# A change to a kernel

A Trainium2 kernel in raw Bass. Each change is traced through the code before it is run; then its result is given, and at the end why.

## The inputs

From the reference program:

~~~python
kernel_name = 'mk_seq_postln_d1_jaxref_r8_59e7ca'
~~~

The reference program's inputs, by name, type and shape:

~~~text
L0_attn_x: float32 [32, 256, 128]
L0_attn_W_in: float32 [512, 128]
L0_attn_conv_w: float32 [256, 1, 4]
L0_attn_conv_b: float32 [256]
L0_attn_W_x: float32 [33, 256]
L0_attn_A_log: float32 [256, 16]
L0_attn_D_param: float32 [256]
L0_attn_W_dt: float32 [256, 1]
L0_attn_b_dt: float32 [256]
L0_attn_W_out: float32 [128, 256]
L0_ffn_w1_w: float32 [512, 128]
L0_ffn_w1_s: float32 [512]
L0_ffn_w2_w: float32 [512, 128]
L0_ffn_w2_s: float32 [512]
L0_ffn_h1_w: float32 [512, 512]
L0_ffn_h1_s: float32 [512]
L0_ffn_h2_w: float32 [512, 512]
L0_ffn_h2_s: float32 [512]
L0_ffn_w3_w: float32 [128, 512]
L0_ffn_w3_s: float32 [128]
~~~

## The kernel

This version passes the check below. Parts that the changes do not touch are left out, as marked.

~~~python
from contextlib import ExitStack
import numpy as np
import concourse.bass as bass
from concourse import mybir
F32 = mybir.dt.float32
ALU = mybir.AluOpType
ACT = mybir.ActivationFunctionType
P = 128
SEQS, SEQ, DM = 32, 256, 128
DI, NS, TAPS = 256, 16, 4
NC = DI // P
HID = 512
NH = HID // P
TB = 512
NT = TB // P
PER = TB // SEQ
NB = SEQS * SEQ // TB
SN, SD = 8, 16
NG = NS // SN
GT = 4
GROUPS = NG * DI // SD // GT
TILES = GROUPS * GT
STEPS = TILES // 2
HALF = STEPS // NC
PARITIES = 2
LOADS = NC * PARITIES
SLOTS = 3
DA_RING = 8
H_PAIRS = 4
P_PAIRS = 4
AHEAD = 6
EPS = 1e-5
CW, CB, DP, WD, BD = 0, 4, 5, 6, 7
CHP = 8
def states_of(k):
    return (0, 0, 1, 1, 1, 1, 0, 0)[k]
def build(nc, xT, xtok, win, wx, chp, alog, cwrow, sel, wout, w1, w2, h1, h2, w3, scales, w3s, ident_in, out):
    with ExitStack() as ctx:
        def sb(name, shape, dt=F32):
            return ctx.enter_context(nc.sbuf_tensor(name, shape, dt))
        def ps(name, shape):
            return ctx.enter_context(nc.psum_tensor(name, shape, F32))
        def sem(name):
            return ctx.enter_context(nc.semaphore(name))
        win_sb = sb("win_sb", [P, 2 * DI])
# ... lines 46 to 54 left out
        sc_sb = sb("sc_sb", [P, 4, NH])
        negA = sb("negA", [P, TILES])
        sel_sb = sb("sel_sb", [P, PARITIES, 2 * SD])
        diagD = sb("diagD", [P, NC, P])
        ident = sb("ident", [P, P])
        mhalf, eps = sb("mhalf", [P, NT]), sb("eps", [P, NT])
        xT_sb = sb("xT_sb", [P, TB])
        xtok_sb = sb("xtok_sb", [P, NT, DM])
        conv = sb("conv", [P, NC, TB])
        xs = sb("xs", [P, 2, NC, TB])
# ... lines 65 to 67 left out
        dts = sb("dts", [P, NC, TB])
        xds = sb("xds", [P, NC, TB])
        brep = sb("brep", [P, NG, TB])
        crep = sb("crep", [P, 2, NG, TB])
        dtr = sb("dtr", [P, SLOTS, GT, TB])
        xdr = sb("xdr", [P, SLOTS, GT, TB])
        dA = sb("dA", [P, DA_RING, TB])
# ... lines 75 to 90 left out
        scr_rows = nc.dram_tensor("scr_rows", [2, 2 * NS, TB], F32, kind="Internal").ap()
        scr_dt = nc.dram_tensor("scr_dt", [2, NC, PARITIES, SD, GT, TB], F32, kind="Internal").ap()
        scr_xd = nc.dram_tensor("scr_xd", [2, NC, PARITIES, SD, GT, TB], F32, kind="Internal").ap()
        U = [ps(f"U{i}", [P, TB]) for i in range(2)]
        X = ps("X", [P, TB])
        Y = [ps(f"Y{c}", [P, TB]) for c in range(NC)]
        G = [ps(f"G{i}", [P, TB]) for i in range(3)]
        s_win, s_chp, s_ident, s_wx, s_weights = (sem("s_win"), sem("s_chp"), sem("s_ident"), sem("s_wx"),
                                                  sem("s_weights"))
        s_alog, s_cw, s_wc1, s_sel, s_diag = sem("s_alog"), sem("s_cw"), sem("s_wc1"), sem("s_sel"), sem("s_diag")
        s_zero, s_aexp, s_aneg, s_w3s = sem("s_zero"), sem("s_aexp"), sem("s_aneg"), sem("s_w3s")
        s_pre0, s_soft0 = sem("s_pre0"), sem("s_soft0")
        s_dt0, s_xd0 = sem("s_dt0"), sem("s_xd0")
        s_xT, s_xtok = sem("s_xT"), sem("s_xtok")
        s_ip, s_conv0, s_tap, s_c1, s_xs = sem("s_ip"), sem("s_conv0"), sem("s_tap"), sem("s_c1"), sem("s_xs")
        s_conv1 = sem("s_conv1")
        s_z, s_zc, s_zs = sem("s_z"), sem("s_zc"), sem("s_zs")
        s_pr, s_rows, s_store = sem("s_pr"), sem("s_rows"), sem("s_store")
        s_b = [sem(f"s_b{g}") for g in range(NG)]
        s_c = [[sem(f"s_c{par}{g}") for g in range(NG)] for par in range(2)]
        s_dtb, s_pre, s_soft, s_dt, s_xd = sem("s_dtb"), sem("s_pre"), sem("s_soft"), sem("s_dt"), sem("s_xd")
        s_dts = [sem(f"s_dts{c}") for c in range(NC)]
        s_xds = [sem(f"s_xds{c}") for c in range(NC)]
        s_dtr = [sem(f"s_dtr{i}") for i in range(SLOTS)]
        s_xdr = [sem(f"s_xdr{i}") for i in range(SLOTS)]
        s_X, s_start = sem("s_X"), sem("s_start")
        s_dA, s_u, s_h, s_p, s_y = sem("s_dA"), sem("s_u"), sem("s_h"), sem("s_p"), sem("s_y")
        s_gate, s_op = sem("s_gate"), sem("s_op")
        s_r1, s_l1, s_rs1, s_x1, s_x1t, s_x1c = (sem("s_r1"), sem("s_l1"), sem("s_rs1"), sem("s_x1"), sem("s_x1t"),
# ... lines 120 to 125 left out
        def halves(x):
            return x.rearrange("p (s t) -> p s t", s=PER)
        def flat(x):
            return x.rearrange("p a b -> p (a b)")
        def tile_of(x, t):
            return x[:, t * P:(t + 1) * P]
        G0, G1, G2, Y0, Y1 = G[0][:], G[1][:], G[2][:], Y[0][:], Y[1][:]
        BROWS0, BDT0 = U[1][:], G2
        BROWS, BDT = G1, G2
        BZ = G2
        BOUT, BX1, BW3 = Y1, Y1, G0
        BGATE = (G2, G1, Y1, G2)
        BUP = (Y1, G2, G1, G0)
        BH1 = (G0, G1, G2, G0)
        BH2 = (G1, G2, G0, G1)
        BLAST = (U[0][:], U[1][:], X[:], Y0)
        def bank_in(b):
            return G0 if b < 2 else Y0
        def bank_c1(b):
            return G1 if b < 2 else Y0
        def rows_of(b, t):
            return scr_rows[b % 2, :, t * P:(t + 1) * P]
        def load_of(k):
            c, i = divmod(k, GROUPS // NC)
            return c, i % PARITIES, i < PARITIES
        def group_no(b, c, e):
            return LOADS * b + PARITIES * c + e
        def slot_of(b, k):
            c, e, _ = load_of(k)
            return group_no(b, c, e) % SLOTS
        def rounds(run):
            for j in range(NB + 2):
                run(j, j < NB, j + 2 < NB, j + 1 < NB, 1 <= j <= NB, j >= 2)
        block = ctx.enter_context(nc.Block())
        @block.sync
        def _(sp):
            def load_xT(b):
                sp.dma_start(xT_sb[:], xT[:, bass.ts(b, TB)]).then_inc(s_xT, 16)
            def store_rows(b, ts):
                for t in ts:
                    sp.dma_start(rows_of(b, t), rows[t * 2 * NS:(t + 1) * 2 * NS, :]).then_inc(s_store, 16)
            def spread_C(b, gs):
                for g in gs:
                    piece = scr_rows[b % 2, NS + g * SN:NS + (g + 1) * SN, :]
                    sp.dma_start(crep[:, b % 2, g, :], piece.unsqueeze(0).to_broadcast([SD, SN, TB])).then_inc(s_c[b % 2][g], 16)
            def spread_B(b, g):
                if b > 0:
                    sp.wait_ge(s_X, 3 * b - g)
                piece = scr_rows[b % 2, g * SN:(g + 1) * SN, :]
                sp.dma_start(brep[:, g, :], piece.unsqueeze(0).to_broadcast([SD, SN, TB])).then_inc(s_b[g], 16)
            def store_steps(b, c, scr, x, s_stored):
                to = scr[b % 2, c].rearrange("e d q t -> q (e d) t")
                for q in range(GT):
                    sp.dma_start(to[q], x[q * 2 * SD:(q + 1) * 2 * SD, c, :]).then_inc(s_stored[c], 16)
            def spread_steps(b, c, e, scr, o, s_o):
                slot = group_no(b, c, e) % SLOTS
                piece = scr[b % 2, c, e].rearrange("d q t -> d (q t)")
                sp.dma_start(flat(o[:, slot, :, :]), piece.unsqueeze(1).to_broadcast([SD, SN, GT * TB])).then_inc(s_o[slot], 16)
            load_xT(0)
            sp.dma_start(wc1[:], cwrow.to_broadcast([P, TAPS * P])).then_inc(s_cw, 16)
            sp.dma_start(wx_sb[:], wx.rearrange("(c p) m -> p c m", p=P)).then_inc(s_wx, 16)
            sp.dma_start(ident[:], ident_in).then_inc(s_ident, 16)
            sp.dma_start(sel_sb[:], sel).then_inc(s_sel, 16)
            sp.dma_start(sc_sb[:], scales).then_inc(s_weights, 16)
            sp.dma_start(wout_sb[:], wout.rearrange("(c p) m -> p c m", p=P)).then_inc(s_weights, 16)
            sp.wait_ge(s_rows, 1)
            store_rows(0, range(0, NT, 2))
            sp.wait_ge(s_store, 16 * NT)
            spread_B(0, 0)
            spread_C(0, (0,))
            sp.wait_ge(s_dt, 1)
            store_steps(0, 0, scr_dt, dts, s_dts)
            sp.wait_ge(s_xd, 1)
            store_steps(0, 0, scr_xd, xds, s_xds)
            sp.wait_ge(s_dts[0], 16 * GT)
            spread_steps(0, 0, 0, scr_dt, dtr, s_dtr)
            sp.wait_ge(s_xds[0], 16 * GT)
            spread_steps(0, 0, 0, scr_xd, xdr, s_xdr)
            spread_steps(0, 0, 1, scr_dt, dtr, s_dtr)
            spread_steps(0, 0, 1, scr_xd, xdr, s_xdr)
            spread_B(0, 1)
            spread_C(0, (1,))
            sp.wait_ge(s_z, 2)
            load_xT(1)
            sp.wait_ge(s_dt, 2)
            store_steps(0, 1, scr_dt, dts, s_dts)
            sp.wait_ge(s_xd, 2)
            store_steps(0, 1, scr_xd, xds, s_xds)
            sp.wait_ge(s_dts[1], 16 * GT)
            spread_steps(0, 1, 0, scr_dt, dtr, s_dtr)
            sp.wait_ge(s_xds[1], 16 * GT)
            spread_steps(0, 1, 0, scr_xd, xdr, s_xdr)
            sp.dma_start(w1_sb[:], w1).then_inc(s_weights, 16)
            sp.dma_start(w2_sb[:], w2).then_inc(s_weights, 16)
            sp.dma_start(h1_sb[:], h1.rearrange("(c p) m -> p c m", p=P)).then_inc(s_weights, 16)
            sp.dma_start(h2_sb[:], h2.rearrange("(c p) m -> p c m", p=P)).then_inc(s_weights, 16)
            sp.dma_start(w3_sb[:], w3.rearrange("(c p) m -> p c m", p=P)).then_inc(s_weights, 16)
            sp.dma_start(w3s_sb, w3s.to_broadcast([P, DM])).then_inc(s_weights, 16)
            def run(j, scan, intake, front, back, tail):
                I, A, F, T = j + 2, j + 1, j - 1, j - 2
                if scan and j > 0:
                    sp.wait_ge(s_u, TILES * j)
                    spread_steps(j, 1, 0, scr_xd, xdr, s_xdr)
                if scan:
                    sp.wait_ge(s_dA, TILES * j + 3 * GT)
                    spread_steps(j, 1, 1, scr_dt, dtr, s_dtr)
                    if back:
                        sp.wait_ge(s_r1, F + 1)
                    sp.dma_start(xtok_sb[:], xtok[bass.ts(j, TB), :].rearrange("(t p) m -> p t m", p=P)).then_inc(s_xtok, 16)
                if intake:
                    sp.wait_ge(s_c1, A + 1)
                    sp.wait_ge(s_z, 2 * A + 2)
                    load_xT(I)
                if scan:
                    sp.wait_ge(s_u, TILES * j + 3 * GT)
                    spread_steps(j, 1, 1, scr_xd, xdr, s_xdr)
                if front:
                    sp.wait_ge(s_rows, A + 1)
                    store_rows(A, range(NT))
                    sp.wait_ge(s_dt, 2 * A + 1)
                    store_steps(A, 0, scr_dt, dts, s_dts)
                    sp.wait_ge(s_xd, 2 * A + 1)
                    store_steps(A, 0, scr_xd, xds, s_xds)
                if front:
                    sp.wait_ge(s_dts[0], 16 * GT * (A + 1))
                    sp.wait_ge(s_dA, TILES * j + 4 * GT)
                    spread_steps(A, 0, 0, scr_dt, dtr, s_dtr)
                    sp.wait_ge(s_dt, 2 * A + 2)
                    store_steps(A, 1, scr_dt, dts, s_dts)
                    sp.wait_ge(s_xds[0], 16 * GT * (A + 1))
                    sp.wait_ge(s_u, TILES * j + 4 * GT)
                    spread_steps(A, 0, 0, scr_xd, xdr, s_xdr)
                    sp.wait_ge(s_xd, 2 * A + 2)
                    store_steps(A, 1, scr_xd, xds, s_xds)
                    sp.wait_ge(s_store, 16 * NT * (A + 1))
                    spread_B(A, 0)
                    spread_C(A, (0,))
                if front:
                    sp.wait_ge(s_dA, TILES * j + 7 * GT)
                    spread_steps(A, 0, 1, scr_dt, dtr, s_dtr)
                    sp.wait_ge(s_u, TILES * j + 7 * GT)
                    spread_steps(A, 0, 1, scr_xd, xdr, s_xdr)
                    spread_B(A, 1)
                    spread_C(A, (1,))
                if tail:
                    sp.wait_ge(s_yo, T + 1)
                    sp.dma_start(out[bass.ts(T, TB), :].rearrange("(t p) m -> p t m", p=P), yo[:]).then_inc(s_out, 16)
                if front:
                    sp.wait_ge(s_dts[1], 16 * GT * (A + 1))
                    sp.wait_ge(s_dA, TILES * A)
                    spread_steps(A, 1, 0, scr_dt, dtr, s_dtr)
                    sp.wait_ge(s_xds[1], 16 * GT * (A + 1))
# ... lines 278 to 280 left out
        def _(pool):
            def add_dt(b, c):
                pool.wait_ge(s_soft, 4 * b - 4 + 2 * c + 2)
                nc.gpsimd.tensor_tensor(dts[:, c, :], dts[:, c, :], soft[:, c, :], ALU.add).then_inc(s_dt, 1)
            def times_dt(b, c):
                pool.wait_ge(s_dt, 2 * b + 1 + c)
                pool.wait_ge(s_xs, 2 * b + 1 + c)
                if b > 0:
                    pool.wait_ge(s_xds[c], 16 * GT * b)
                nc.gpsimd.tensor_tensor(xds[:, c, :], dts[:, c, :], xs[:, b % 2, c, :], ALU.mult).then_inc(s_xd, 1)
            def output_term(b, v):
                g = states_of(v // 2)
                if v in (0, HALF // 2):
                    pool.wait_ge(s_c[b % 2][g], 16 * (b // 2 + 1))
                if v >= P_PAIRS or b > 0:
                    pool.wait_ge(s_y, GROUPS * b + (v - P_PAIRS) // 2 + 1)
                pool.wait_ge(s_h, TILES * b + 2 * v + 2)
                hs, qs = 2 * (v % H_PAIRS), 2 * (v % P_PAIRS)
                nc.gpsimd.tensor_tensor(pb[:, qs:qs + 2, :], hb[:, hs:hs + 2, :],
                                        crep[:, b % 2, g:g + 1, :].to_broadcast([P, 2, TB]), ALU.mult).then_inc(s_p, 1)
            def rsqrt(mv, ve, rs, s_l, s_rs, b):
                pool.wait_ge(s_l, 2 * b + 2)
                nc.gpsimd.tensor_tensor(ve[:], mv[:, :, 1], eps[:], ALU.add).then_inc(s_rs, 1)
                pool.wait_ge(s_rs, 2 * b + 1)
                nc.gpsimd.tensor_tensor(rs[:], ve[:], mhalf[:], ALU.pow).then_inc(s_rs, 1)
            def normalise(o, r, mv, ve, rs, s_l, s_rs, s_cent, s_o, b):
                rsqrt(mv, ve, rs, s_l, s_rs, b)
                nc.gpsimd.tensor_tensor(o[:], r[:], mv[:, :, 0:1].to_broadcast([P, NT, DM]), ALU.subtract).then_inc(s_cent, 1)
                pool.wait_ge(s_rs, 2 * b + 2)
                pool.wait_ge(s_cent, b + 1)
                nc.gpsimd.tensor_tensor(o[:], o[:], rs[:].unsqueeze(2).to_broadcast([P, NT, DM]), ALU.mult).then_inc(s_o, 1)
# ... lines 312 to 321 left out
            def run(j, scan, intake, front, back, tail):
                I, A, F, T = j + 2, j + 1, j - 1, j - 2
                for v in range(STEPS):
                    if v == 4 and back:
                        rF = r1[:, F % 2, :, :]
                        normalise(rF, rF, mv1, ve1, rs1, s_l1, s_rs1, s_cent1, s_x1, F)
                    if v == 13 and tail:
                        if j == NB + 1:
                            rsqrt(mv2, ve2, rs2, s_l2, s_rs2, T)
                            continue
                        normalise(yo, r2, mv2, ve2, rs2, s_l2, s_rs2, s_cent2, s_yo, T)
                    if v in (7, 8) and back:
                        for m in range(2 * (v - 7), 2 * (v - 7) + 2):
                            pool.wait_ge(s_sg, 4 * F + 1 + m)
                            pool.wait_ge(s_upc, 4 * F + 1 + m)
                            nc.gpsimd.tensor_tensor(hid[:, m, :], hid[:, m, :], up[:, m, :], ALU.mult).then_inc(s_hid, 1)
                    if v == 9 and front:
                        add_dt(A, 0)
                        times_dt(A, 0)
                    if v == 11 and front:
                        add_dt(A, 1)
                    if v == 12 and front:
                        times_dt(A, 1)
                    if scan:
                        output_term(j, v)
            rounds(run)
        @block.scalar
        def _(act):
            def decay(b, u):
                k, q = divmod(u, GT)
                c, e, fresh = load_of(k)
                slot = slot_of(b, k)
                if fresh and q == 0:
                    act.wait_ge(s_dtr[slot], 16 * (group_no(b, c, e) // SLOTS + 1))
                if u >= DA_RING or b > 0:
                    act.wait_ge(s_h, TILES * b + u - DA_RING + 1)
                nc.scalar.activation(halves(dA[:, u % DA_RING, :])[:, :, 1:SEQ], halves(dtr[:, slot, q, :])[:, :, 1:SEQ],
                                     ACT.Exp, scale=negA[:, u:u + 1]).then_inc(s_dA, 1)
            def fill_X(b, i):
                g = i % 2
                if i < 2:
                    act.wait_ge(s_b[g], 16 * (b + 1))
                if b > 0 or i > 0:
                    act.wait_ge(s_u, TILES * b + (0, 2 * GT, 6 * GT)[i])
                nc.scalar.activation(X[:], brep[:, g, :], ACT.Copy).then_inc(s_X, 1)
            def conv_first(b):
                act.wait_ge(s_ip, b + 1)
                nc.scalar.activation(conv[:, 0, :], bank_in(b), ACT.Identity, bias=chp_sb[:, 0, CB:CB + 1],
                                     scale=chp_sb[:, 0, CW + TAPS - 1:CW + TAPS]).then_inc(s_conv0, 1)
            def copy_conv(b):
                act.wait_ge(s_c1, b + 1)
                nc.scalar.activation(conv[:, 1, :], bank_c1(b), ACT.Identity, bias=chp_sb[:, 1, CB:CB + 1]).then_inc(s_conv1, 1)
            def silu_conv(b, c):
                if c == 0:
                    act.wait_ge(s_tap, 3 * b + 3)
                else:
                    act.wait_ge(s_conv1, b + 1)
                nc.scalar.activation(xs[:, b % 2, c, :], conv[:, c, :], ACT.Silu).then_inc(s_xs, 1)
            def copy_z(b, c):
                act.wait_ge(s_z, 2 * b + 1 + c)
                nc.scalar.activation(zs[:, b % 2, c, :], BZ, ACT.Copy).then_inc(s_zc, 1)
            def silu_z(b):
                act.wait_ge(s_zc, 2 * b + 2)
                z = flat(zs[:, b % 2, :, :])
                nc.scalar.activation(z, z, ACT.Silu).then_inc(s_zs, 1)
            def copy_rows(b):
                act.wait_ge(s_pr, b + 1)
                if b > 0:
                    act.wait_ge(s_store, 16 * NT * b)
                nc.scalar.activation(rows[:], (BROWS if b else BROWS0)[:, 0:P], ACT.Copy).then_inc(s_rows, 1)
# ... lines 392 to 402 left out
            def softplus_part(c, f):
                o = soft if f == ACT.Abs else dts
                nc.scalar.activation(o[:, c, :], BDT0, f, bias=chp_sb[:, c, BD:BD + 1],
                                     scale=chp_sb[:, c, WD:WD + 1]).then_inc(s_pre0, 1)
            def softplus_rest(c):
                act.wait_ge(s_pre0, 2 * c + 2)
                nc.scalar.activation(soft[:, c, :], soft[:, c, :], ACT.Exp, scale=-1.0).then_inc(s_soft0, 1)
                act.wait_ge(s_soft0, 2 * c + 1)
                nc.scalar.activation(soft[:, c, :], soft[:, c, :], ACT.Ln, bias=1.0).then_inc(s_soft0, 1)
            def gelu(o, kind, banks, s_in, s_done, b, ms):
                for m in ms:
                    act.wait_ge(s_in, 4 * b + 1 + m)
                    nc.scalar.activation(o[:, m, :], banks[m], ACT.Gelu, scale=sc_sb[:, kind, m:m + 1]).then_inc(s_done, 1)
# ... lines 416 to 436 left out
            softplus_rest(1)
            act.wait_ge(s_alog, 16)
            nc.scalar.activation(negA[:], negA[:], ACT.Exp).then_inc(s_aexp, 1)
            act.wait_ge(s_aexp, 1)
            nc.scalar.mul(negA[:], negA[:], -1.0).then_inc(s_aneg, 1)
            copy_z(0, 0)
            copy_z(0, 1)
            fill_X(0, 0)
            act.wait_ge(s_aneg, 1)
            act.wait_ge(s_zero, 3)
            for u in range(AHEAD):
                decay(0, u)
            def run(j, scan, intake, front, back, tail):
                I, A, F, T = j + 2, j + 1, j - 1, j - 2
                if j == 1:
                    act.wait_ge(s_weights, 16 * 8)
                for v in range(STEPS):
# ... lines 454 to 461 left out
                            decay(A, u - TILES)
                    if v == 3 and scan:
                        fill_X(j, 1)
                    if v == 0 and j == 0:
                        conv_first(1)
                    if v == 2 and j == 0:
                        copy_conv(1)
                    if v == 1 and tail:
                        gelu(g2, 3, BH2, s_h2, s_g2, T, (0, 1))
                    if v == 3 and front:
                        copy_z(A, 0)
                    if v == 4 and tail:
                        gelu(g2, 3, BH2, s_h2, s_g2, T, (2, 3))
                    if v == (1 if back else 4) and front:
                        silu_conv(A, 0)
                        silu_conv(A, 1)
                        act.preload_act_table_set("natural_log_exp_and_others")
# ... lines 479 to 512 left out
        def _(dve):
            def taps(b):
                for s in range(1, TAPS):
                    k = TAPS - 1 - s
                    if s == 1:
                        dve.wait_ge(s_conv0, b + 1)
                    else:
                        dve.wait_ge(s_tap, 3 * b + s - 1)
                    acc = halves(conv[:, 0, :])[:, :, s:SEQ]
                    nc.vector.scalar_tensor_tensor(out=acc, in0=halves(bank_in(b))[:, :, 0:SEQ - s],
                                                   scalar=chp_sb[:, 0, CW + k:CW + k + 1], in1=acc,
                                                   op0=ALU.mult, op1=ALU.add).then_inc(s_tap, 1)
            def gate(b, c):
                dve.wait_ge(s_y, GROUPS * b + GROUPS // NC * (c + 1))
                dve.wait_ge(s_zs, b + 1)
                if b > 0:
                    dve.wait_ge(s_op, b)
                nc.vector.tensor_tensor(gT[:, c, :], Y[c][:], zs[:, b % 2, c, :], ALU.mult).then_inc(s_gate, 1)
# ... lines 531 to 550 left out
            dve.wait_ge(s_xs, 2)
            nc.vector.tensor_tensor(xds[:, 0, :], dts[:, 0, :], xs[:, 0, 0, :], ALU.mult).then_inc(s_xd, 1)
            def run(j, scan, intake, front, back, tail):
                I, A, F, T = j + 2, j + 1, j - 1, j - 2
                for v in range(STEPS):
                    if scan:
                        k, q = divmod(2 * v, GT)
                        c, e, fresh = load_of(k)
                        slot = slot_of(j, k)
                        if fresh and q == 0:
                            dve.wait_ge(s_xdr[slot], 16 * (group_no(j, c, e) // SLOTS + 1))
                        if v in (0, 4, 12):
                            dve.wait_ge(s_X, 3 * j + 1 + (0, 4, 12).index(v))
                        for i in range(2):
                            if v > 0 or j > 0:
                                dve.wait_ge(s_h, TILES * j + 2 * v + i - 1)
                            nc.vector.tensor_tensor(U[i][:], X[:], xdr[:, slot, q + i, :], ALU.mult).then_inc(s_u, 1)
                        if v >= H_PAIRS or j > 0:
                            dve.wait_ge(s_p, STEPS * j + v - H_PAIRS + 1)
                        for i in range(2):
                            u = 2 * v + i
                            dve.wait_ge(s_dA, TILES * j + u + 1)
                            dve.wait_ge(s_u, TILES * j + u + 1)
                            nc.vector.tensor_tensor_scan(hb[:, 2 * (v % H_PAIRS) + i, :], dA[:, u % DA_RING, :], U[i][:],
                                                         0.0, ALU.mult, ALU.add).then_inc(s_h, 1)
                    if v == 1 and j == 0:
                        taps(1)
                    if v == 1 and back:
                        gate(F, 1)
                    if v == 1 and j == 1:
                        dve.wait_ge(s_weights, 16 * 8)
                        nc.vector.tensor_tensor(w3_sb[:], w3_sb[:], w3s_sb.unsqueeze(1).to_broadcast([P, NH, DM]),
                                                ALU.mult).then_inc(s_w3s, 1)
# ... lines 584 to 619 left out
        @block.tensor
        def _(pe):
            def in_proj(b):
                nc.tensor.matmul(bank_in(b), win_sb[:, 0:P], xT_sb[:], start=True, stop=True).then_inc(s_ip, 1)
            def in_conv(b):
                for s in range(TAPS):
                    last = nc.tensor.matmul(halves(bank_c1(b))[:, :, s:SEQ], wc1[:, TAPS - 1 - s, :],
                                            halves(xT_sb[:])[:, :, 0:SEQ - s], start=(s == 0), stop=(s == TAPS - 1),
                                            skip_group_check=True)
                last.then_inc(s_c1, 1)
            def z_proj(b, c):
                nc.tensor.matmul(BZ, win_sb[:, DI + c * P:DI + (c + 1) * P], xT_sb[:], start=True, stop=True).then_inc(s_z, 1)
            def rows_proj(b):
                for c in (0, 1) if b else (1, 0):
                    pe.wait_ge(s_xs, (2 * b + 1 + c) if b else 2 - c)
                    for t in range(NT):
                        quarter = slice(t * 2 * NS, (t + 1) * 2 * NS)
                        last = nc.tensor.matmul((BROWS if b else BROWS0)[quarter, 0:P], wx_sb[:, c, 0:2 * NS],
                                                tile_of(xs[:, b % 2, c, :], t), start=(c == (0 if b else 1)),
                                                stop=(c == (1 if b else 0)), skip_group_check=True,
                                                tile_position=(0, t * 2 * NS))
                last.then_inc(s_pr, 1)
            def dt_proj(b):
                for c in range(NC):
                    last = nc.tensor.matmul(BDT if b else BDT0, wx_sb[:, c, 2 * NS:2 * NS + 1].to_broadcast([P, P]),
                                            xs[:, b % 2, c, :], start=(c == 0), stop=(c == NC - 1))
                last.then_inc(s_dtb, 1)
            def start_sum(b, c):
                if b > 0:
                    pe.wait_ge(s_gate, 2 * b - 1 + c)
                pe.wait_ge(s_xs, 2 * b + 1 + c)
                nc.tensor.matmul(Y[c][:], diagD[:, c, :], xs[:, b % 2, c, :], start=True, stop=False,
                                 skip_group_check=True).then_inc(s_start, 1)
            def sum_group(b, k):
                c, e, _ = load_of(k)
                pe.wait_ge(s_p, STEPS * b + 2 * k + 2)
                for q in range(GT):
                    rows32 = slice(q * 2 * SD, (q + 1) * 2 * SD)
                    last = nc.tensor.matmul(Y[c][rows32, :], sel_sb[:, e, :], pb[:, (GT * k + q) % (2 * P_PAIRS), :],
                                            start=False, stop=(k % (GROUPS // NC) == GROUPS // NC - 1),
                                            skip_group_check=True, tile_position=(0, q * 2 * SD))
                last.then_inc(s_y, 1)
            def hidden(to, w, m, x, s_x, s_done, b):
                for k in range(NH):
                    if m == 0:
                        pe.wait_ge(s_x, 4 * b + 1 + k)
                    last = nc.tensor.matmul(to, w[:, k, m * P:(m + 1) * P], x[:, k, :], start=(k == 0), stop=(k == NH - 1))
                last.then_inc(s_done, 1)
            def gate_proj(b, m):
                nc.tensor.matmul(BGATE[m], w1_sb[:, m * P:(m + 1) * P], x1T[:], start=True, stop=True).then_inc(s_ga, 1)
            def up_proj(b, m):
                nc.tensor.matmul(BUP[m], w2_sb[:, m * P:(m + 1) * P], x1T[:], start=True, stop=True).then_inc(s_up, 1)
            def down_last(b):
                pe.wait_ge(s_g2, 4 * b + 4)
                for t in range(NT):
                    for k in range(NH):
                        last = nc.tensor.matmul(BLAST[t][:, 0:P], tile_of(g2[:, k, :], t), w3_sb[:, k, :],
                                                start=(k == 0), stop=(k == NH - 1), skip_group_check=True)
                    last.then_inc(s_w3t, 1)
            def down(b):
                pe.wait_ge(s_w3s, 1)
                pe.wait_ge(s_g2, 4 * b + 4)
                for k in range(NH):
                    for t in range(NT):
                        last = nc.tensor.matmul(tile_of(BW3, t), tile_of(g2[:, k, :], t), w3_sb[:, k, :],
                                                start=(k == 0 and t == 0), stop=(k == NH - 1), skip_group_check=True)
                last.then_inc(s_w3, 1)
            def out_proj(b):
                pe.wait_ge(s_gate, 2 * b + 2)
                for t in range(NT):
                    for c in range(NC):
                        last = nc.tensor.matmul(tile_of(BOUT, t), tile_of(gT[:, c, :], t), wout_sb[:, c, :],
                                                start=(t == 0 and c == 0), stop=(c == NC - 1), skip_group_check=True)
                last.then_inc(s_op, 1)
            def turn_x1(b):
                pe.wait_ge(s_x1, b + 1)
                for t in range(NT):
                    last = nc.tensor.transpose(tile_of(BX1, t), x1[:, b % 2, t, :], ident[:])
                last.then_inc(s_x1t, 1)
            pe.wait_ge(s_win, 16)
            pe.wait_ge(s_xT, 16)
            in_proj(0)
            pe.wait_ge(s_wc1, 1)
            in_conv(0)
            pe.wait_ge(s_wx, 16)
            rows_proj(0)
            dt_proj(0)
            pe.wait_ge(s_pre0, 4)
            z_proj(0, 0)
            pe.wait_ge(s_zc, 1)
            z_proj(0, 1)
            pe.wait_ge(s_ident, 16)
            pe.wait_ge(s_diag, NC)
            pe.wait_ge(s_sel, 16)
            def run(j, scan, intake, front, back, tail):
                I, A, F, T = j + 2, j + 1, j - 1, j - 2
                if j == 1:
                    pe.wait_ge(s_weights, 16 * 8)
                for v in range(STEPS):
                    if v == 1 and back:
                        sum_group(F, GROUPS - 1)
                    if v >= 3 and v % 2 and scan:
                        sum_group(j, (v - 3) // 2)
                    if v == 0 and j == 0:
                        pe.wait_ge(s_xT, 16 * 2)
                        pe.wait_ge(s_tap, 3)
                        in_proj(1)
                    if v == 1 and j == 0:
                        in_conv(1)
                    if v == 0 and tail and j != NB:
                        hidden(BH2[1], h2_sb, 1, g1, s_g1, s_h2, T)
                    if v == 1 and tail and j != NB:
                        hidden(BH2[2], h2_sb, 2, g1, s_g1, s_h2, T)
                    if v == 2 and scan:
                        if j > 0 and front:
                            pe.wait_ge(s_conv1, A + 1)
                        start_sum(j, 0)
                    if v == 2 and front:
                        if tail:
                            pe.wait_ge(s_g2, 4 * T + 2)
                        elif back:
# ... lines 741 to 746 left out
                    if v == 3 and tail:
                        pe.wait_ge(s_g2, 4 * T + 1)
                        hidden(BH2[3], h2_sb, 3, g1, s_g1, s_h2, T)
                    if v == 4 and front:
                        pe.wait_ge(s_zc, 2 * A + 1)
                        z_proj(A, 1)
                    if v == 4 and tail:
# ... lines 754 to 802 left out
                            pe.wait_ge(s_rows, A + 1)
                        hidden(BH1[1], h1_sb, 1, hid, s_hid, s_h1, F)
                    if v == 10 and intake:
                        pe.wait_ge(s_xT, 16 * I + 16)
                        pe.wait_ge(s_gate, 2 * j + 1)
                        in_proj(I)
                    if v == 13 and intake:
                        pe.wait_ge(s_tap, 3 * I + 3)
                        in_conv(I)
                    if v == 11 and back:
# ... lines 813 to 825 left out
def kernel(L0_attn_x, L0_attn_W_in, L0_attn_conv_w, L0_attn_conv_b, L0_attn_W_x, L0_attn_A_log, L0_attn_D_param,
# ... lines 827 to 830 left out
    def arr(a):
        return np.asarray(a)
    def chan(a, k):
        return arr(a).reshape(NC, P, k).transpose(1, 0, 2)
    x = arr(L0_attn_x).reshape(SEQS * SEQ, DM)
    chp = np.concatenate([chan(L0_attn_conv_w, TAPS), chan(L0_attn_conv_b, 1), chan(L0_attn_D_param, 1),
                          chan(L0_attn_W_dt, 1), chan(L0_attn_b_dt, 1)], axis=2)
    by_tile = arr(L0_attn_A_log).reshape(NC, GT, PARITIES, SD, NG, SN)
    alog = np.stack([by_tile[k // (GROUPS // NC), q, k % PARITIES, :, states_of(k), :].reshape(P)
                     for k in range(GROUPS) for q in range(GT)], axis=1)
    sel = np.zeros((SD, SN, PARITIES, PARITIES, SD), dtype=np.float32)
    for d in range(SD):
        for e in range(PARITIES):
            sel[d, :, e, e, d] = 1.0
    cwrow = arr(L0_attn_conv_w).reshape(DI, TAPS)[P:].T.reshape(1, TAPS * P)
    scales = np.stack([arr(s).reshape(NH, P).T for s in (L0_ffn_w1_s, L0_ffn_w2_s, L0_ffn_h1_s, L0_ffn_h2_s)], axis=1)
    ins = {
        "xT": x.T, "xtok": x, "win": arr(L0_attn_W_in).T, "wx": arr(L0_attn_W_x).T, "chp": chp, "alog": alog,
        "cwrow": cwrow, "sel": sel.reshape(P, PARITIES, 2 * SD),
        "wout": arr(L0_attn_W_out).T, "w1": arr(L0_ffn_w1_w).T, "w2": arr(L0_ffn_w2_w).T,
        "h1": arr(L0_ffn_h1_w).T, "h2": arr(L0_ffn_h2_w).T, "w3": arr(L0_ffn_w3_w).T, "scales": scales,
        "w3s": arr(L0_ffn_w3_s).reshape(1, DM), "ident_in": np.eye(P, dtype=np.float32),
# ... lines 853 to 855 left out
    for name, a in ins.items():
        arrays[f"{name}_d"] = np.ascontiguousarray(a)
        args[name] = nc.dram_tensor(f"{name}_d", list(a.shape), mybir.dt.from_np(arrays[f"{name}_d"].dtype),
                                    kind="ExternalInput").ap()
    args["out"] = nc.dram_tensor("out_d", [SEQS * SEQ, DM], F32, kind="ExternalOutput").ap()
# ... lines 861 to 864 left out
~~~

## The check

Each version is built for the chip and then run in the instruction-level simulator with its race detector on. The run must end, and the outputs must be finite and agree with the reference within bounds. A version can fail by a data race, a semaphore race, a deadlock, NaN or inf, wrong values, a read of memory that it has not written, or a refusal by the build. The simulator fills memory that was never written with NaN and refuses most reads of bytes that still belong to an earlier tile. The race detector takes semaphore waits and drains, with what follows from them, as order. Queue order serves between TensorE's matmuls and transposes, except in the row-tile case below; on another engine it does not order a compute instruction's write after an earlier compute instruction's read, whatever the distance. It also counts as data races, when nothing orders them, two engines on one PSUM bank and 32-partition quadrant, reads included; two matmuls from different row tiles of one tiling mode into one bank and quadrant; and two Pool instructions in which different Q7 cores both read or both write the same 16 partitions, the cores being counted from each operand's start partition. A wait on an engine's compute instruction covers its earlier compute instructions. Most reads of SBUF or PSUM bytes last written under another tensor's name are refused, padding included.

## Change 1, to the kernel above

~~~diff
--- before.py
+++ after.py
@@ -34,7 +34,7 @@
 CHP = 8
 def states_of(k):
     return (0, 0, 1, 1, 1, 1, 0, 0)[k]
-def build(nc, xT, xtok, win, wx, chp, alog, cwrow, sel, wout, w1, w2, h1, h2, w3, scales, w3s, ident_in, out):
+def build(nc, xT, xtok, win, wx, chp, alog, cwrow, sel, rep, wout, w1, w2, h1, h2, w3, scales, w3s, ident_in, out):
     with ExitStack() as ctx:
         def sb(name, shape, dt=F32):
             return ctx.enter_context(nc.sbuf_tensor(name, shape, dt))
@@ -55,10 +55,11 @@
         sc_sb = sb("sc_sb", [P, 4, NH])
         negA = sb("negA", [P, TILES])
         sel_sb = sb("sel_sb", [P, PARITIES, 2 * SD])
+        rep_sb = sb("rep_sb", [P, PARITIES, P])
         diagD = sb("diagD", [P, NC, P])
         ident = sb("ident", [P, P])
         mhalf, eps = sb("mhalf", [P, NT]), sb("eps", [P, NT])
-        xT_sb = sb("xT_sb", [P, TB])
+        xT_sb = sb("xT_sb", [P, 2, TB])
         xtok_sb = sb("xtok_sb", [P, NT, DM])
         conv = sb("conv", [P, NC, TB])
         xs = sb("xs", [P, 2, NC, TB])
@@ -97,11 +98,11 @@
         G = [ps(f"G{i}", [P, TB]) for i in range(3)]
         s_win, s_chp, s_ident, s_wx, s_weights = (sem("s_win"), sem("s_chp"), sem("s_ident"), sem("s_wx"),
                                                   sem("s_weights"))
-        s_alog, s_cw, s_wc1, s_sel, s_diag = sem("s_alog"), sem("s_cw"), sem("s_wc1"), sem("s_sel"), sem("s_diag")
+        s_alog, s_cw, s_wc1, s_sel, s_diag, s_rep = sem("s_alog"), sem("s_cw"), sem("s_wc1"), sem("s_sel"), sem("s_diag"), sem("s_rep")
         s_zero, s_aexp, s_aneg, s_w3s = sem("s_zero"), sem("s_aexp"), sem("s_aneg"), sem("s_w3s")
         s_pre0, s_soft0 = sem("s_pre0"), sem("s_soft0")
         s_dt0, s_xd0 = sem("s_dt0"), sem("s_xd0")
-        s_xT, s_xtok = sem("s_xT"), sem("s_xtok")
+        s_xT, s_xtok = [sem(f"s_xT{i}") for i in range(2)], sem("s_xtok")
         s_ip, s_conv0, s_tap, s_c1, s_xs = sem("s_ip"), sem("s_conv0"), sem("s_tap"), sem("s_c1"), sem("s_xs")
         s_conv1 = sem("s_conv1")
         s_z, s_zc, s_zs = sem("s_z"), sem("s_zc"), sem("s_zs")
@@ -113,6 +114,7 @@
         s_xds = [sem(f"s_xds{c}") for c in range(NC)]
         s_dtr = [sem(f"s_dtr{i}") for i in range(SLOTS)]
         s_xdr = [sem(f"s_xdr{i}") for i in range(SLOTS)]
+        s_rdt, s_rxd = sem("s_rdt"), sem("s_rxd")
         s_X, s_start = sem("s_X"), sem("s_start")
         s_dA, s_u, s_h, s_p, s_y = sem("s_dA"), sem("s_u"), sem("s_h"), sem("s_p"), sem("s_y")
         s_gate, s_op = sem("s_gate"), sem("s_op")
@@ -130,7 +132,8 @@
         def tile_of(x, t):
             return x[:, t * P:(t + 1) * P]
         G0, G1, G2, Y0, Y1 = G[0][:], G[1][:], G[2][:], Y[0][:], Y[1][:]
-        BROWS0, BDT0 = U[1][:], G2
+        BROWS0, BDT0 = U[1][:], U[0][:]
+        BREP = (G0, G1, G2, Y1)
         BROWS, BDT = G1, G2
         BZ = G2
         BOUT, BX1, BW3 = Y1, Y1, G0
@@ -145,13 +148,17 @@
             return G1 if b < 2 else Y0
         def rows_of(b, t):
             return scr_rows[b % 2, :, t * P:(t + 1) * P]
-        def load_of(k):
+        def by_product(b, k):
+            return b == 0 and k < 3
+        def load_of(b, k):
             c, i = divmod(k, GROUPS // NC)
-            return c, i % PARITIES, i < PARITIES
+            return c, i % PARITIES, k == 3 if b == 0 and c == 0 else i < PARITIES
+        def loads_up_to(n):
+            return n // SLOTS + (0 if n % SLOTS == 0 else 1)
         def group_no(b, c, e):
             return LOADS * b + PARITIES * c + e
         def slot_of(b, k):
-            c, e, _ = load_of(k)
+            c, e, _ = load_of(b, k)
             return group_no(b, c, e) % SLOTS
         def rounds(run):
             for j in range(NB + 2):
@@ -160,7 +167,7 @@
         @block.sync
         def _(sp):
             def load_xT(b):
-                sp.dma_start(xT_sb[:], xT[:, bass.ts(b, TB)]).then_inc(s_xT, 16)
+                sp.dma_start(xT_sb[:, b % 2, :], xT[:, bass.ts(b, TB)]).then_inc(s_xT[b % 2], 16)
             def store_rows(b, ts):
                 for t in ts:
                     sp.dma_start(rows_of(b, t), rows[t * 2 * NS:(t + 1) * 2 * NS, :]).then_inc(s_store, 16)
@@ -182,12 +189,14 @@
                 piece = scr[b % 2, c, e].rearrange("d q t -> d (q t)")
                 sp.dma_start(flat(o[:, slot, :, :]), piece.unsqueeze(1).to_broadcast([SD, SN, GT * TB])).then_inc(s_o[slot], 16)
             load_xT(0)
+            sp.dma_start(rep_sb[:], rep).then_inc(s_rep, 16)
             sp.dma_start(wc1[:], cwrow.to_broadcast([P, TAPS * P])).then_inc(s_cw, 16)
             sp.dma_start(wx_sb[:], wx.rearrange("(c p) m -> p c m", p=P)).then_inc(s_wx, 16)
             sp.dma_start(ident[:], ident_in).then_inc(s_ident, 16)
             sp.dma_start(sel_sb[:], sel).then_inc(s_sel, 16)
             sp.dma_start(sc_sb[:], scales).then_inc(s_weights, 16)
             sp.dma_start(wout_sb[:], wout.rearrange("(c p) m -> p c m", p=P)).then_inc(s_weights, 16)
+            load_xT(1)
             sp.wait_ge(s_rows, 1)
             store_rows(0, range(0, NT, 2))
             sp.wait_ge(s_store, 16 * NT)
@@ -197,24 +206,22 @@
             store_steps(0, 0, scr_dt, dts, s_dts)
             sp.wait_ge(s_xd, 1)
             store_steps(0, 0, scr_xd, xds, s_xds)
+            spread_B(0, 1)
             sp.wait_ge(s_dts[0], 16 * GT)
-            spread_steps(0, 0, 0, scr_dt, dtr, s_dtr)
+            spread_steps(0, 0, 1, scr_dt, dtr, s_dtr)
             sp.wait_ge(s_xds[0], 16 * GT)
-            spread_steps(0, 0, 0, scr_xd, xdr, s_xdr)
-            spread_steps(0, 0, 1, scr_dt, dtr, s_dtr)
             spread_steps(0, 0, 1, scr_xd, xdr, s_xdr)
-            spread_B(0, 1)
-            spread_C(0, (1,))
-            sp.wait_ge(s_z, 2)
-            load_xT(1)
             sp.wait_ge(s_dt, 2)
             store_steps(0, 1, scr_dt, dts, s_dts)
             sp.wait_ge(s_xd, 2)
             store_steps(0, 1, scr_xd, xds, s_xds)
+            spread_C(0, (1,))
             sp.wait_ge(s_dts[1], 16 * GT)
             spread_steps(0, 1, 0, scr_dt, dtr, s_dtr)
             sp.wait_ge(s_xds[1], 16 * GT)
             spread_steps(0, 1, 0, scr_xd, xdr, s_xdr)
+            spread_steps(0, 1, 1, scr_dt, dtr, s_dtr)
+            spread_steps(0, 1, 1, scr_xd, xdr, s_xdr)
             sp.dma_start(w1_sb[:], w1).then_inc(s_weights, 16)
             sp.dma_start(w2_sb[:], w2).then_inc(s_weights, 16)
             sp.dma_start(h1_sb[:], h1.rearrange("(c p) m -> p c m", p=P)).then_inc(s_weights, 16)
@@ -227,8 +234,9 @@
                     sp.wait_ge(s_u, TILES * j)
                     spread_steps(j, 1, 0, scr_xd, xdr, s_xdr)
                 if scan:
-                    sp.wait_ge(s_dA, TILES * j + 3 * GT)
-                    spread_steps(j, 1, 1, scr_dt, dtr, s_dtr)
+                    if j > 0:
+                        sp.wait_ge(s_dA, TILES * j + 3 * GT)
+                        spread_steps(j, 1, 1, scr_dt, dtr, s_dtr)
                     if back:
                         sp.wait_ge(s_r1, F + 1)
                     sp.dma_start(xtok_sb[:], xtok[bass.ts(j, TB), :].rearrange("(t p) m -> p t m", p=P)).then_inc(s_xtok, 16)
@@ -236,7 +244,7 @@
                     sp.wait_ge(s_c1, A + 1)
                     sp.wait_ge(s_z, 2 * A + 2)
                     load_xT(I)
-                if scan:
+                if scan and j > 0:
                     sp.wait_ge(s_u, TILES * j + 3 * GT)
                     spread_steps(j, 1, 1, scr_xd, xdr, s_xdr)
                 if front:
@@ -349,13 +357,15 @@
         def _(act):
             def decay(b, u):
                 k, q = divmod(u, GT)
-                c, e, fresh = load_of(k)
+                c, e, fresh = load_of(b, k)
                 slot = slot_of(b, k)
-                if fresh and q == 0:
-                    act.wait_ge(s_dtr[slot], 16 * (group_no(b, c, e) // SLOTS + 1))
+                if by_product(b, k):
+                    act.wait_ge(s_rdt, u + 1)
+                elif fresh and q == 0:
+                    act.wait_ge(s_dtr[slot], 16 * loads_up_to(group_no(b, c, e)))
                 if u >= DA_RING or b > 0:
                     act.wait_ge(s_h, TILES * b + u - DA_RING + 1)
-                nc.scalar.activation(halves(dA[:, u % DA_RING, :])[:, :, 1:SEQ], halves(dtr[:, slot, q, :])[:, :, 1:SEQ],
+                nc.scalar.activation(halves(dA[:, u % DA_RING, :])[:, :, 1:SEQ], halves(BREP[q] if by_product(b, k) else dtr[:, slot, q, :])[:, :, 1:SEQ],
                                      ACT.Exp, scale=negA[:, u:u + 1]).then_inc(s_dA, 1)
             def fill_X(b, i):
                 g = i % 2
@@ -439,12 +449,12 @@
             nc.scalar.activation(negA[:], negA[:], ACT.Exp).then_inc(s_aexp, 1)
             act.wait_ge(s_aexp, 1)
             nc.scalar.mul(negA[:], negA[:], -1.0).then_inc(s_aneg, 1)
-            copy_z(0, 0)
-            copy_z(0, 1)
-            fill_X(0, 0)
             act.wait_ge(s_aneg, 1)
             act.wait_ge(s_zero, 3)
-            for u in range(AHEAD):
+            for u in range(2):
+                decay(0, u)
+            fill_X(0, 0)
+            for u in range(2, AHEAD):
                 decay(0, u)
             def run(j, scan, intake, front, back, tail):
                 I, A, F, T = j + 2, j + 1, j - 1, j - 2
@@ -462,17 +472,19 @@
                             decay(A, u - TILES)
                     if v == 3 and scan:
                         fill_X(j, 1)
-                    if v == 0 and j == 0:
+                    if v == 2 and j == 0:
                         conv_first(1)
-                    if v == 2 and j == 0:
                         copy_conv(1)
+                        copy_z(0, 0)
+                    if v == 3 and j == 0:
+                        copy_z(0, 1)
                     if v == 1 and tail:
                         gelu(g2, 3, BH2, s_h2, s_g2, T, (0, 1))
-                    if v == 3 and front:
+                    if v == (3 if back else 4) and front:
                         copy_z(A, 0)
                     if v == 4 and tail:
                         gelu(g2, 3, BH2, s_h2, s_g2, T, (2, 3))
-                    if v == (1 if back else 4) and front:
+                    if v == (1 if back else 5) and front:
                         silu_conv(A, 0)
                         silu_conv(A, 1)
                         act.preload_act_table_set("natural_log_exp_and_others")
@@ -555,16 +567,24 @@
                 for v in range(STEPS):
                     if scan:
                         k, q = divmod(2 * v, GT)
-                        c, e, fresh = load_of(k)
+                        c, e, fresh = load_of(j, k)
                         slot = slot_of(j, k)
                         if fresh and q == 0:
-                            dve.wait_ge(s_xdr[slot], 16 * (group_no(j, c, e) // SLOTS + 1))
-                        if v in (0, 4, 12):
+                            dve.wait_ge(s_xdr[slot], 16 * loads_up_to(group_no(j, c, e)))
+                        if by_product(j, k):
+                            dve.wait_ge(s_b[states_of(k)], 16)
+                        elif v == 6 and j == 0:
+                            dve.wait_ge(s_X, 2)
+                        elif v in (0, 4, 12):
                             dve.wait_ge(s_X, 3 * j + 1 + (0, 4, 12).index(v))
                         for i in range(2):
                             if v > 0 or j > 0:
                                 dve.wait_ge(s_h, TILES * j + 2 * v + i - 1)
-                            nc.vector.tensor_tensor(U[i][:], X[:], xdr[:, slot, q + i, :], ALU.mult).then_inc(s_u, 1)
+                            if by_product(j, k):
+                                dve.wait_ge(s_rxd, 2 * v + i + 1)
+                                nc.vector.tensor_tensor(U[i][:], BREP[q + i], brep[:, states_of(k), :], ALU.mult).then_inc(s_u, 1)
+                            else:
+                                nc.vector.tensor_tensor(U[i][:], X[:], xdr[:, slot, q + i, :], ALU.mult).then_inc(s_u, 1)
                         if v >= H_PAIRS or j > 0:
                             dve.wait_ge(s_p, STEPS * j + v - H_PAIRS + 1)
                         for i in range(2):
@@ -573,7 +593,7 @@
                             dve.wait_ge(s_u, TILES * j + u + 1)
                             nc.vector.tensor_tensor_scan(hb[:, 2 * (v % H_PAIRS) + i, :], dA[:, u % DA_RING, :], U[i][:],
                                                          0.0, ALU.mult, ALU.add).then_inc(s_h, 1)
-                    if v == 1 and j == 0:
+                    if v == 4 and j == 0:
                         taps(1)
                     if v == 1 and back:
                         gate(F, 1)
@@ -620,15 +640,16 @@
         @block.tensor
         def _(pe):
             def in_proj(b):
-                nc.tensor.matmul(bank_in(b), win_sb[:, 0:P], xT_sb[:], start=True, stop=True).then_inc(s_ip, 1)
+                pe.wait_ge(s_xT[b % 2], 16 * (b // 2 + 1))
+                nc.tensor.matmul(bank_in(b), win_sb[:, 0:P], xT_sb[:, b % 2, :], start=True, stop=True).then_inc(s_ip, 1)
             def in_conv(b):
                 for s in range(TAPS):
                     last = nc.tensor.matmul(halves(bank_c1(b))[:, :, s:SEQ], wc1[:, TAPS - 1 - s, :],
-                                            halves(xT_sb[:])[:, :, 0:SEQ - s], start=(s == 0), stop=(s == TAPS - 1),
+                                            halves(xT_sb[:, b % 2, :])[:, :, 0:SEQ - s], start=(s == 0), stop=(s == TAPS - 1),
                                             skip_group_check=True)
                 last.then_inc(s_c1, 1)
             def z_proj(b, c):
-                nc.tensor.matmul(BZ, win_sb[:, DI + c * P:DI + (c + 1) * P], xT_sb[:], start=True, stop=True).then_inc(s_z, 1)
+                nc.tensor.matmul(BZ, win_sb[:, DI + c * P:DI + (c + 1) * P], xT_sb[:, b % 2, :], start=True, stop=True).then_inc(s_z, 1)
             def rows_proj(b):
                 for c in (0, 1) if b else (1, 0):
                     pe.wait_ge(s_xs, (2 * b + 1 + c) if b else 2 - c)
@@ -651,7 +672,7 @@
                 nc.tensor.matmul(Y[c][:], diagD[:, c, :], xs[:, b % 2, c, :], start=True, stop=False,
                                  skip_group_check=True).then_inc(s_start, 1)
             def sum_group(b, k):
-                c, e, _ = load_of(k)
+                c, e, _ = load_of(b, k)
                 pe.wait_ge(s_p, STEPS * b + 2 * k + 2)
                 for q in range(GT):
                     rows32 = slice(q * 2 * SD, (q + 1) * 2 * SD)
@@ -696,18 +717,29 @@
                 for t in range(NT):
                     last = nc.tensor.transpose(tile_of(BX1, t), x1[:, b % 2, t, :], ident[:])
                 last.then_inc(s_x1t, 1)
+            def replicate(e, q, x, s_o):
+                rows32 = slice(q * 2 * SD, (q + 1) * 2 * SD)
+                nc.tensor.matmul(BREP[q], rep_sb[rows32, e, :], x[rows32, 0, :], start=True, stop=True,
+                                 skip_group_check=True, tile_position=(q * 2 * SD, 0)).then_inc(s_o, 1)
             pe.wait_ge(s_win, 16)
-            pe.wait_ge(s_xT, 16)
             in_proj(0)
             pe.wait_ge(s_wc1, 1)
             in_conv(0)
             pe.wait_ge(s_wx, 16)
             rows_proj(0)
             dt_proj(0)
-            pe.wait_ge(s_pre0, 4)
-            z_proj(0, 0)
-            pe.wait_ge(s_zc, 1)
-            z_proj(0, 1)
+            pe.wait_ge(s_rep, 16)
+            pe.wait_ge(s_dt, 1)
+            for q in range(GT):
+                replicate(0, q, dts, s_rdt)
+            pe.wait_ge(s_xd, 1)
+            for k in range(3):
+                for q in range(GT):
+                    pe.wait_ge(s_dA, GT * k + q + 1)
+                    replicate(k % PARITIES, q, xds, s_rxd)
+                for q in range(GT) if k < 2 else ():
+                    pe.wait_ge(s_u, GT * k + q + 1)
+                    replicate(1 - k % PARITIES, q, dts, s_rdt)
             pe.wait_ge(s_ident, 16)
             pe.wait_ge(s_diag, NC)
             pe.wait_ge(s_sel, 16)
@@ -720,12 +752,16 @@
                         sum_group(F, GROUPS - 1)
                     if v >= 3 and v % 2 and scan:
                         sum_group(j, (v - 3) // 2)
-                    if v == 0 and j == 0:
-                        pe.wait_ge(s_xT, 16 * 2)
-                        pe.wait_ge(s_tap, 3)
+                    if v == 1 and j == 0:
+                        pe.wait_ge(s_u, 3 * GT - 3)
                         in_proj(1)
-                    if v == 1 and j == 0:
+                        pe.wait_ge(s_u, 3 * GT - 2)
                         in_conv(1)
+                        pe.wait_ge(s_u, 3 * GT - 1)
+                        z_proj(0, 0)
+                    if v == 3 and j == 0:
+                        pe.wait_ge(s_zc, 1)
+                        z_proj(0, 1)
                     if v == 0 and tail and j != NB:
                         hidden(BH2[1], h2_sb, 1, g1, s_g1, s_h2, T)
                     if v == 1 and tail and j != NB:
@@ -734,7 +770,7 @@
                         if j > 0 and front:
                             pe.wait_ge(s_conv1, A + 1)
                         start_sum(j, 0)
-                    if v == 2 and front:
+                    if v == (2 if back else 4) and front:
                         if tail:
                             pe.wait_ge(s_g2, 4 * T + 2)
                         elif back:
@@ -747,7 +783,7 @@
                     if v == 3 and tail:
                         pe.wait_ge(s_g2, 4 * T + 1)
                         hidden(BH2[3], h2_sb, 3, g1, s_g1, s_h2, T)
-                    if v == 4 and front:
+                    if v == (4 if back else 5) and front:
                         pe.wait_ge(s_zc, 2 * A + 1)
                         z_proj(A, 1)
                     if v == 4 and tail:
@@ -803,7 +839,6 @@
                             pe.wait_ge(s_rows, A + 1)
                         hidden(BH1[1], h1_sb, 1, hid, s_hid, s_h1, F)
                     if v == 10 and intake:
-                        pe.wait_ge(s_xT, 16 * I + 16)
                         pe.wait_ge(s_gate, 2 * j + 1)
                         in_proj(I)
                     if v == 13 and intake:
@@ -842,11 +877,12 @@
     for d in range(SD):
         for e in range(PARITIES):
             sel[d, :, e, e, d] = 1.0
+    rep = np.tile(sel.reshape(P, PARITIES, 2 * SD).transpose(2, 1, 0), (GT, 1, 1))
     cwrow = arr(L0_attn_conv_w).reshape(DI, TAPS)[P:].T.reshape(1, TAPS * P)
     scales = np.stack([arr(s).reshape(NH, P).T for s in (L0_ffn_w1_s, L0_ffn_w2_s, L0_ffn_h1_s, L0_ffn_h2_s)], axis=1)
     ins = {
         "xT": x.T, "xtok": x, "win": arr(L0_attn_W_in).T, "wx": arr(L0_attn_W_x).T, "chp": chp, "alog": alog,
-        "cwrow": cwrow, "sel": sel.reshape(P, PARITIES, 2 * SD),
+        "cwrow": cwrow, "sel": sel.reshape(P, PARITIES, 2 * SD), "rep": rep,
         "wout": arr(L0_attn_W_out).T, "w1": arr(L0_ffn_w1_w).T, "w2": arr(L0_ffn_w2_w).T,
         "h1": arr(L0_ffn_h1_w).T, "h2": arr(L0_ffn_h2_w).T, "w3": arr(L0_ffn_w3_w).T, "scales": scales,
         "w3s": arr(L0_ffn_w3_s).reshape(1, DM), "ident_in": np.eye(P, dtype=np.float32),
~~~

### Trace

1. Hunks in order.
- `build` gains `rep`. `rep_sb` [128,2,128] is new and `xT_sb` becomes [128,2,512]. `s_rep`, `s_xT[2]`, `s_rdt` and `s_rxd` are new.
- `BDT0` moves from G2 to U[0]; `BREP` is (G0,G1,G2,Y1). `by_product`, `loads_up_to` and a block-aware `load_of` are added.
- SP: x loads use two slots and `load_xT(1)` is early. The spread of (0,0,0) is dropped. `spread_B(0,1)` moves earlier, `spread_C(0,(1,))` moves later, and (0,1,1) moves into the prologue.
- ACT: `decay` reads BREP for k<3. `fill_X(0,0)` follows two decays. `conv_first(1)`, `copy_conv(1)`, `copy_z` and `silu_conv` move later.
- DVE: U comes from BREP times brep for k<3. A wait on s_X 2 is placed at v=6, and `taps(1)` moves to v=4.
- PE: `replicate` is new. `in_proj(1)`, `in_conv(1)` and the z projections move, and the waits on s_pre0 and s_tap go.
- Host: `rep` is built and passed.

2. Values of `rep`. `sel` reshaped is [p=(d,n), e, (e',d')], and it is 1 where e'=e and d'=d. The transpose gives [(e',d'), e, p], tiled 4 times into [128,2,128]. `replicate(e,q)` therefore gives out[8d+n] = x[32q+16e+d]. The DRAM route stores x[32q+16e+d] at scr[e,d,q] and broadcasts it to partition 8d+n. The two agree. For k=0,1,2 the parity is 0,1,0. The xd pass uses `k % PARITIES`, and the next dt pass uses `1 - k % PARITIES`, giving 1 then 0. Correct.

3. Legality. `rep_sb[rows32, e, :]` is [32,128] and `x[rows32,0,:]` is [32,512], both starting at partition 32q, which matches tile row 32q. The output is 128 partitions of one 2 KiB bank at column 0. The Trainium skill's TensorE page says the tile position must equal the operands' start partitions, and it does. Each row tile has its own bank, so no two row tiles share one. DVE reads one PSUM operand (BREP) and one SBUF operand (brep), within the limit of one PSUM tensor input.

4. First writes to BREP. G0 was read by `conv_first(0)` and `taps(0)`, G1 by ACT's Silu of the channel-1 convolution. PE waits for s_dt 1. `rows_proj(0)` has already waited for both values of s_xs, which follow those readers. `dts` and `xds` for c=0 are complete under s_dt 1 and s_xd 1, and `rep_sb` under s_rep 16.

5. Bank handshake. The dt copies for u=0..3 raise s_rdt to 4. ACT reads bank q and gives s_dA q+1. PE waits `GT*k+q+1` and overwrites with xd, giving s_rxd q+1. DVE waits `2*v+i+1`, reads, and gives s_u q+1. PE waits that and writes dt for u=4+q. At k=1, q=2: s_dA 7, s_rxd 7, s_u 7, then s_rdt 11. Last: k=2, q=3 waits s_dA 12 and gives s_rxd 12. Every reuse has a wait.

6. Does U[0] get overwritten while softplus still reads `BDT0`? DVE's first U[0] write needs s_rxd 1, which needs s_dA 1. That decay follows the softplus and row reads on ACT, and its completion covers them. U[1] closes the same way.

7. Is there a cycle in the prologue? ACT decays 0 and 1, then `fill_X(0,0)` needs only s_b[0], issued by SP without any s_X wait. Decay 4 needs s_rdt 5, hence s_u 1. DVE gives that at v=0 after s_b[0] and s_rxd 1. PE can post xd 3 and 4 once ACT does decays 2 and 3. No cycle.

8. Round 0, start. PE must pass s_dA 12, which is decay 11. The run's decay lines are partly left out; with AHEAD=6 and two per step, decay 11 falls at v=2, and the printed `decay(A, ...)` line stands before `conv_first(1)`. Decays 8..11 wait for s_h 1..4, available. PE then waits s_u 9: DVE v=4 writes U before waiting for s_p. `in_proj(1)` overwrites G0, and s_u 10 frees G1. `conv_first(1)` follows, so `taps(1)` after v=4 can finish; its scans needed s_p 1, which Pool gives from s_h 2 and crep 0.

9. s_u 11 comes at DVE v=5, needing s_h 9, done at v=4. Then `z_proj(0,0)` uses G2, whose readers are past. ACT copies it at v=2; PE v=3 runs `sum_group(0,0)` after s_p 2, then s_zc 1 and `z_proj(0,1)`. ACT at v=3 does decays 12 and 13 and `fill_X(0,1)` with s_u 8, then the copy. Pool v=4 needs s_y 1, available, and crep 1. SP issues that spread after s_dt 2 and s_xd 2, which do not depend on the scan in printed lines. DVE v=6 waits s_X 2. Progress continues.

10. `z_proj(1,0)` at v=4 overwrites G2 after `copy_z(0,1)`. Its guard for j=0 lies in left-out lines, so it is not guessed at. `z_proj(1,1)` waits s_zc 3, from ACT v=4, and `silu_conv` at v=5 waits s_tap 6, from DVE v=4. Both are reachable.

11. Y1 is read by DVE for u=11. The place of `start_sum(0,1)` is left out, but the first c=1 sum is at PE v=11. From v=7 PE has waited s_p 6, which implies s_h 12 and s_u 12.

12. Slots. Slot 0 first receives group 3: `loads_up_to(3)`=1, and group 6 gives 2. Slot 1: groups 1, 4 give 1, 2. Slot 2: groups 2, 5 give 1, 2. These match the DMAs issued. Fresh is true in block 0 at k=3, 4, 5. The early load of group 3 finds slot 0 unused. Group 4 into slot 1 waits s_dA 16 and s_u 16, past k=3; group 5 waits 28; group 6 waits s_dA 32 and, in round 1, s_u 32.

13. X and brep. At k=3 the state group is 1, which is what `fill_X(0,1)` writes. DVE also reads brep directly, at v=0..3 for group 0 and v=4,5 for group 1. `spread_B(1,0)` follows s_u 16 on SP and `spread_B(1,1)` follows s_u 28, so both overwrites come after.

14. xT. `load_xT(2)` waits s_c1 2 and s_z 4, past every read of slot 0. `in_proj(2)` waits s_xT[0] 32 and `in_proj(1)` waits s_xT[1] 16. One load per semaphore is in flight.

15. New readers of xds and dts. Pool rewrites xds[:,0] at v=9, having waited s_h 18 at v=8, hence s_rxd 12. ACT rewrites dts after decays that waited s_rdt 12; the exact place is left out. `conv_first(1)` overwrites conv after s_ip 2, and PE had waited both s_xs beforehand, so the earlier silu reads are ordered.

16. Space grows by 1 KiB for rep and 2 KiB for xT per partition. The total cannot be formed because declarations are left out.

17. No fault follows from the printed lines. The riskiest new access is PE overwriting a BREP bank between ACT's and DVE's reads, closed by `pe.wait_ge(s_dA, GT * k + q + 1)` and `pe.wait_ge(s_u, GT * k + q + 1)`. Remaining doubt is the hidden guard of G2 in round 0 and the SBUF total. The forecast is a pass.

Verdict before the run: it passes the check (chance of passing: 77 in 100).

### Result

The version passed the check.

## Why change 1 passed

A near version failed with a data race:

~~~text
PsumBankConflict: PSUM bank conflict (core 0): DVE READ(X) and the earlier Activation WRITE(X) both use PSUM bank 2, partitions 0-31, and nothing orders them: the earlier instruction is Activation instruction #38 and engine DVE is only synchronized with Activation instructions through #33.
Prior Instruction I-2507 : ACT Activation wait:S[s_u]>=8 out=[dt.float32@X_set:[[512, 128], [1, 512]]] in=[dt.float32@brep_set+512:[[1024, 128], [1, 512]], 0, 1, 0] func=ActivationFunctionType.Copy  update:S[s_X]++1
[cut]
~~~

From that version to this one:

~~~diff
--- before.py
+++ after.py
@@ -574,4 +574,6 @@
                         if by_product(j, k):
                             dve.wait_ge(s_b[states_of(k)], 16)
+                        elif v == 6 and j == 0:
+                            dve.wait_ge(s_X, 2)
                         elif v in (0, 4, 12):
                             dve.wait_ge(s_X, 3 * j + 1 + (0, 4, 12).index(v))
~~~

The change makes DVE skip X for k<3 in block 0. Its first read of X is then at v=6 (k=3), which needs state group 1, the data `fill_X(0, 1)` writes. In the kernel before the change, v=4 took `dve.wait_ge(s_X, 3 * j + 1 + (0, 4, 12).index(v))`, that is 2. Now v=4 falls in the `by_product` branch and only waits on `s_b`. The next X wait would be 3, at v=12.

The line `elif v == 6 and j == 0: dve.wait_ge(s_X, 2)` restores the order. The near version lacks it. Its message names the ACT write of X with `wait:S[s_u]>=8` and `brep_set+512`, which is `fill_X(0, 1)`, as instruction #38, with DVE synchronized only through #33. Counting the printed ACT order back from #38 (two decays, `copy_z(0, 0)`, `copy_conv(1)`), #33 is likely `conv_first(1)`, which `taps(1)` waits on.

The deciding rule is the checker's, confirmed by the message: two engines on one bank and quadrant need an order. The Trainium skill's PSUM page says the chip does not arbitrate such a collision either. Without the wait DVE could also multiply by the older group 0 contents; that outcome on a chip was not run.

The trace in hindsight. The forecast was right. Step 1 is false in a detail: it says that `copy_conv(1)` moves later and that `in_conv(1)` moves, but `copy_conv(1)` stays at ACT v=2 and `in_conv(1)` stays at PE v=1, where it gains a wait on `s_u`. Steps 8 and 9 use the right places, so the forecast does not rest on this.

Steps 9 and 13 carry the deciding place: "DVE v=6 waits s_X 2" and "the state group is 1, which is what `fill_X(0,1)` writes". Step 9 counts the wait only for progress, and neither step says that v=4 lost its X wait or that this is the first X read. Step 17 names the BREP handshake as the riskiest access instead; its counts hold (s_dA 12, s_rxd 12, s_u 12).

Steps 8, 10, 11 and 15 lean on left-out lines. The pass settles the doubts about G2's guard in round 0, in the simulator, and the SBUF total.

To carry over. When some iterations stop reading a shared buffer, find the first iteration that still reads it and check that it takes the wait for the latest refill, since the wait may have sat on a skipped iteration.
